# A change to a kernel

A Trainium2 kernel in raw Bass. Each change is traced through the code before it is run; then its result is given, and at the end why.

## The inputs

From the reference program:

~~~python
kernel_name = 'mk_perceiver_d2_seqx_r2_d7f2dc'
~~~

The reference program's inputs, by name, type and shape:

~~~text
x: float32 [1, 512, 512]
ctx_1024: float32 [1, 8192, 512]
mask_S2_ik0: int32 [8192]
L0_xattn_qkv_w: float32 [1536, 512]
L0_xattn_proj_w: float32 [512, 512]
L0_xattn_proj_b: float32 [512]
L0_attn_sin: float32 [2048, 32]
L0_attn_cos: float32 [2048, 32]
L0_attn_decay: float32 [16, 2, 1]
L0_attn_Wq: float32 [512, 512]
L0_attn_Wv: float32 [512, 512]
L0_attn_Wo: float32 [512, 512]
L0_attn_Wg: float32 [512, 512]
L0_attn_ln_g: float32 [512]
L0_attn_ln_b: float32 [512]
L0_ffn_w_gate: float32 [1536, 512]
L0_ffn_w_up: float32 [1536, 512]
L0_ffn_w_down: float32 [512, 1536]
L1_xattn_Wq: float32 [512, 512]
L1_xattn_Wkv: float32 [64, 512]
L1_xattn_Wc: float32 [512, 512]
L1_attn_W_in: float32 [2320, 512]
L1_attn_conv_w: float32 [1280, 4]
L1_attn_conv_b: float32 [1280]
L1_attn_dt_bias: float32 [16]
L1_attn_A_log: float32 [16]
L1_attn_D: float32 [16]
L1_attn_norm_w: float32 [1024]
L1_attn_W_out: float32 [512, 1024]
L1_ffn_w1: float32 [2048, 512]
L1_ffn_conv_w: float32 [2048, 1, 3]
L1_ffn_conv_b: float32 [2048]
L1_ffn_w2: float32 [512, 2048]
~~~

## The kernel

This version passes the check below. Parts that the changes do not touch are left out, as marked.

~~~python
from contextlib import ExitStack
import concourse.bass as bass
from concourse import mybir
F32 = mybir.dt.float32
F16 = mybir.dt.float16
BF16 = mybir.dt.bfloat16
I32 = mybir.dt.int32
U32 = mybir.dt.uint32
ALU = mybir.AluOpType
ACT = mybir.ActivationFunctionType
AX = mybir.AxisListType
RMAX = bass.bass_isa.ReduceOp.max
RADD = bass.bass_isa.ReduceOp.add
P = 128
D = 512
DT = D // P
N = 512
NT = N // P
M = 8192
MT = M // P
CH = 4
# ... lines 22 to 39 left out
F1T = FF1 // P
NEG = -1e30
Q_SCALE = float(D // 8) ** -0.5
def layout(v, np):
    def arr(name):
        return np.asarray(v[name])
    def blocks32(w):
        o, i = w.shape
        return w.reshape(o // QB, QB, i // P, P // QB, QB).transpose(3, 1, 2, 0, 4).reshape(P, (i // P) * o)
    def columns(x):
        return x.reshape(-1, P).T
    ctx = arr("ctx_1024")[0]
    qkv = arr("L0_xattn_qkv_w")
    wkv = arr("L1_xattn_Wkv")
    w_in = arr("L1_attn_W_in")
    out = {
        "x": arr("x")[0],
        "ctx": ctx,
        "ctxT": ctx.T.reshape(DT, P, NCH, CH * P).transpose(2, 1, 0, 3),
        "mask": arr("mask_S2_ik0").reshape(MT, P).T,
        "wq0": qkv[:D], "wk0": qkv[D:2 * D], "wvT0": qkv[2 * D:].T,
        "projT0": arr("L0_xattn_proj_w").T, "projb0": arr("L0_xattn_proj_b"),
        "lam": columns(np.repeat(arr("L0_attn_decay")[:, 1, 0], D // 16)),
        "lng": columns(arr("L0_attn_ln_g")), "lnb": columns(arr("L0_attn_ln_b")),
        "WvT": arr("L0_attn_Wv").T, "WqT": arr("L0_attn_Wq").T, "WgT": arr("L0_attn_Wg").T,
        "WoT": arr("L0_attn_Wo").T,
        "ffnB": np.concatenate([blocks32(arr("L0_ffn_w_" + n)).reshape(P, 4, FF0) for n in ("up", "gate", "down")],
                               axis=1).transpose(1, 0, 2),
        "Wq1T": arr("L1_xattn_Wq").T,
        "Wk1T": np.tile(wkv[:DH].T, (1, P // DH)), "Wv1T": wkv[DH:].T,
        "Wc1T": arr("L1_xattn_Wc").T,
        "WinT": w_in.T,
        "convw": arr("L1_attn_conv_w").reshape(CVT, P, 4).transpose(1, 0, 2), "convb": columns(arr("L1_attn_conv_b")),
        "dtb": arr("L1_attn_dt_bias"), "alog": arr("L1_attn_A_log"), "ssmd": arr("L1_attn_D"),
# ... lines 74 to 84 stand in the diff
            return ctx.enter_context(nc.sbuf_tensor(name, shape, dt))
        def sem(name):
            return ctx.enter_context(nc.semaphore(name))
        X = sb("X", [P, NT, D], F32)
        XN = sb("XN", [P, NT, D], F32)
        XT = sb("XT", [P, DT, N], F32)
        IDENT = sb("IDENT", [P, P], F32)
        ONES = sb("ONES", [P, P], F32)
        MEANW = sb("MEANW", [P, P], F32)
        UPPER = sb("UPPER", [P, P], F32)
        IDENTB = sb("IDENTB", [P, P], BF16)
        FUTUREB = sb("FUTUREB", [P, P], BF16)
        ZROW = sb("ZROW", [1, D], F16)
        MASKI = sb("MASKI", [P, MT], I32)
        MASK = sb("MASK", [P, MT], F32)
        W_RECIP = sb("W_RECIP", [P, 8], F32)
        W_MEAN = sb("W_MEAN", [P, 2], F32)
        MASKC = sb("MASKC", [P, 2, CH], F32)
# ... lines 103 to 137 left out
        small_in = sem("small_in")
        x_in = sem("x_in")
        mask_in = sem("mask_in")
        bias_in = sem("bias_in")
        x_done = sem("x_done")
        out_psum = sem("out_psum")
        ln_stats = sem("ln_stats")
        ln_var = sem("ln_var")
        ln_std = sem("ln_std")
        ln_rstd = sem("ln_rstd")
        ln_xn = sem("ln_xn")
        xt_psum = sem("xt_psum")
        xt_ready = sem("xt_ready")
        dve_order = sem("dve_order")
        settled = sem("settled")
        act_order = sem("act_order")
        pool_order = sem("pool_order")
# ... lines 155 to 161 stand in the diff
                dve.bn_stats(STATS[:, t, :], X[:, t, :]).then_inc(ln_stats, 1)
            dve.wait_ge(ln_stats, NT * (stage + 1))
            for t in range(NT):
                dve.bn_aggr(MV[:, t, :], STATS[:, t, :]).then_inc(ln_var, 1)
            dve.wait_ge(ln_std, stage + 1)
            dve.reciprocal(RSTD[:, :], STD[:, :]).then_inc(ln_rstd, 1)
            dve.wait_ge(ln_rstd, stage + 1)
            for t in range(NT):
                ins = dve.tensor_scalar(XN[:, t, :], X[:, t, :], MV[:, t, 0:1], RSTD[:, t:t + 1],
                                        ALU.subtract, ALU.mult)
                if finish:
                    ins.then_inc(ln_xn, 1)
                else:
# ... lines 175 to 192 stand in the diff
        class Order:
            def __init__(self, eng, s):
                self.eng, self.s, self.n = eng, s, 0
            def add(self, n):
                self.n += n
            def __call__(self, ins):
                self.n += 1
                ins.then_inc(self.s, 1)
                self.eng.wait_ge(self.s, self.n)
            def note(self, ins):
                self.n += 1
                ins.then_inc(self.s, 1)
            def wait(self):
                self.eng.wait_ge(self.s, self.n)
        ST = view(0, [MT, N])
        CR = view(128 * K, [2, CH, 512])
        CHI = view(144 * K, [2, CH, 512], F16)
# ... lines 210 to 256 left out
        def s0_sp(sp):
# ... lines 258 to 261 left out
            with sp.Fori(0, PAIRS) as i:
                for b in range(2):
                    sp.wait_ge(s0_hi, i * 2 + b + 1)
                    sp.wait_ge(s0_lo, i * 2 + b + 1)
                    sp.dma_start(CR[:, b], a["ctxT"][i * 2 + b]).then_inc(s0_chunk[b], 16)
# ... lines 267 to 270 left out
            with sp.Fori(0, PAIRS) as i:
                for b in range(2):
                    sp.wait_ge(s0_c_hi, (i * 2 + b) * CH + 1)
                    sp.wait_ge(s0_c_lo, (i * 2 + b) * CH + 1)
                    sp.dma_start(CR[:, b], ctx_rows[i * 2 + b]).then_inc(s0_row[b], 16)
            sp.wait_ge(pe_marks, PE_MARK["s0_close"])
            sp.dma_start(BIAS, a["projb0"].partition_broadcast(P)).then_inc(bias_in, 16)
            s1_loads(sp)
            s2_loads(sp)
# ... lines 280 to 286 left out
            link(pool.tensor_copy(IDENTB[:, :], IDENT[:, :]))
            link(pool.memset(FUTUREB[:, :], 0.0))
            link(pool.affine_select(out=FUTUREB[:, :], in_=FUTUREB[:, :], compare_op=ALU.is_ge, fill=NEG,
                                    base=0, pattern=[[1, P]], channel_multiplier=-1))
            link(pool.memset(MEANW[:, :], 1.0 / D))
            link(pool.memset(EPSC[:, :], EPS))
            link(pool.memset(ZROW[:, :], 0.0))
            pool.sem_inc(s0_hi, AHEAD_SPLIT)
            pool.sem_inc(s0_lo, AHEAD_SPLIT)
            for s in (s0_scores, s0_c_hi, s0_c_lo, s0_pv):
                pool.sem_inc(s, AHEAD_TILES)
            pool.sem_inc(s0_copied, AHEAD_BANK)
            pool.sem_inc(pool_marks, 1)
            pool.sem_inc(pool_marks, 1)
        def s0_pool(pool, link):
            with pool.Fori(0, PAIRS) as i:
                for b in range(2):
# ... lines 304 to 309 stand in the diff
            pool.wait_ge(s0_max, MT + 1)
            link(pool.partition_all_reduce(COLMAX, RUNMAX, P, RMAX))
            pool.wait_ge(s0_copied, MT + AHEAD_BANK)
            pool.wait_ge(dve_marks, DVE_MARK["s0_mask"])
            with pool.Fori(0, PAIRS) as i:
                for b in range(2):
                    c = i * 2 + b
                    for j in range(CH):
                        pool.tensor_tensor(ST[:, c * CH + j, :], ST[:, c * CH + j, :], COLMAX,
                                           ALU.subtract).then_inc(s0_shift, 1)
                        if j == 0:
# ... lines 321 to 327 stand in the diff
            for c in range(DT):
                act.wait_ge(s0_wqk_psum, c + 1)
                act.copy(WQK[:, c, :], PS[:, 4 + c, :]).then_inc(s0_wqk, 1)
            transpose_x_act(act, 0)
            for c in range(DT):
                act.wait_ge(s0_q_psum, c + 1)
                act.activation(QHI[:, c, :], PS[:, c, :], ACT.Copy, scale=Q_SCALE).then_inc(s0_q_hi, 1)
            with act.Fori(0, PAIRS) as i:
                for b in range(2):
                    for j in range(CH):
                        k = (i * 2 + b) * CH + j
                        act.wait_ge(s0_scores, k + 1 + AHEAD_TILES)
                        act.activation(ST[:, k, :], PS[:, b * CH + j, :], ACT.Copy).then_inc(s0_copied, 1)
            with act.Fori(0, PAIRS) as i:
                for b in range(2):
                    c = i * 2 + b
                    for j in range(CH):
# ... lines 345 to 349 left out
                        settle(act)
# ... lines 351 to 356 left out
        def s0_dve(dve, link):
# ... lines 358 to 374 left out
            with dve.Fori(0, PAIRS) as i:
                for b in range(2):
                    c = i * 2 + b
                    dve.wait_ge(s0_c_lo, c * CH + 1)
                    dve.tensor_copy(MASKC[:, b, :], MASK[:, bass.ds(c * CH, CH)]).then_inc(s0_maskc, 1)
                    dve.wait_ge(s0_maskc, c + 1)
                    dve.wait_ge(s0_pv, c * CH + 1)
                    for j in range(CH):
                        k = c * CH + j
                        dve.wait_ge(s0_c_hi, k + 1 + AHEAD_TILES)
                        dve.scalar_tensor_tensor(out=CLO[:, b, j, :], in0=CR[:, b, j, :],
                                                 scalar=MASKC[:, b, j:j + 1], in1=CHI[:, b, j, :],
# ... lines 387 to 402 left out
            for t in range(NT):
                dve.wait_ge(out_psum, t + 1)
                dve.tensor_tensor(X[:, t, :], PS[:, t, :], X[:, t, :], ALU.add).then_inc(x_done, 1)
        def s0_pe(pe):
# ... lines 407 to 413 left out
            pe.wait_ge(xt_ready, DT)
# ... lines 415 to 422 left out
            with pe.Fori(0, PAIRS) as i:
                for b in range(2):
# ... lines 425 to 427 left out
                    for j in range(CH):
# ... lines 429 to 432 left out
                        for e in range(DT):
                            pe.matmul(bank, CHI[:, b, e, cols], QHI[:, e, :], start=(e == 0), stop=False)
                            pe.matmul(bank, CHI[:, b, e, cols], QLO[:, e, :], start=False, stop=False)
# ... lines 436 to 441 left out
            with pe.Fori(0, PAIRS) as i:
                for b in range(2):
                    for j in range(CH):
# ... lines 445 to 449 left out
                        for t in range(NT):
                            cols = slice(t * P, (t + 1) * P)
                            pe.matmul(PS[:, t, :], PHI[:, j, cols], CHI[:, b, j, :], start=False, stop=False)
                            pe.matmul(PS[:, t, :], PHI[:, j, cols], CLO[:, b, j, :], start=False, stop=False)
                            ins = pe.matmul(PS[:, t, :], PLO[:, j, cols], CHI[:, b, j, :], start=False, stop=False)
# ... lines 455 to 470 left out
            for t in range(NT):
                for c in range(DT):
                    ins = pe.matmul(PS[:, t, :], WVT[:, c, t * P:(t + 1) * P], Z[:, c, :],
                                    start=(c == 0), stop=(c == DT - 1))
                ins.then_inc(out_psum, 1)
        RW = view(18 * K, [4, DT, D])
        STATE = view(50 * K, [DT, N])
        SQ = STATE
        Y = view(58 * K, [DT, N])
        GATE = view(66 * K, [DT, N])
        RSTDB = view(74 * K, [N])
        WABS = view(0, [2, 2048])
        LAM, LNG, LNB = SM[:, 0:DT], SM[:, DT:2 * DT], SM[:, 2 * DT:3 * DT]
        s1_proj = sem("s1_proj")
        s1_state = sem("s1_state")
        s1_y = sem("s1_y")
        s1_gate = sem("s1_gate")
        s1_cent = sem("s1_cent")
# ... lines 489 to 498 stand in the diff
            for dst, name in ((LAM, "lam"), (LNG, "lng"), (LNB, "lnb")):
                sp.dma_start(dst, a[name]).then_inc(w_in[1], 16)
        def s1_pool(pool, link):
            scale_pieces(pool, 0, 10)
# ... lines 503 to 509 stand in the diff
            transpose_x_act(act, 1)
            for e in range(DT):
                for r in (2 * e, 2 * e + 1):
                    act.wait_ge(raw_in[r % 2], 16 * (r // 2 + 1))
                    act.activation(WABS[:, r % 2, :], WABS[:, r % 2, :], ACT.Abs,
                                   accum_out=COLS[:, 48 + r:49 + r]).then_inc(s1_abs, 1)
                add_round(act, 3 + e)
                if e < DT - 1:
                    for r in (2 * e + 2, 2 * e + 3):
                        act.wait_ge(s1_abs, r - 1)
                        act.dma_start(WABS[:, r % 2, :], a["w12"][r]).then_inc(raw_in[r % 2], 16)
                act.wait_ge(s1_proj, 3 * e + 3)
                act.activation(GATE[:, e, :], PS[:, (3 * e + 2) % 8, :], ACT.Silu).then_inc(s1_gate, 1)
            add_round(act, 7)
            for e in range(DT):
                act.wait_ge(s1_cent, e + 1)
# ... lines 526 to 528 left out
        def s1_dve(dve, link):
# ... lines 530 to 541 left out
            dve.wait_ge(s1_y, DT)
            dve.wait_ge(pe_marks, PE_MARK["s1_mean"])
            for e in range(DT):
                dve.tensor_tensor(Y[:, e, :], Y[:, e, :], PS[:, 4, :], ALU.subtract).then_inc(s1_cent, 1)
            dve.wait_ge(act_marks, ACT_MARK["s1_std"])
            dve.reciprocal(RSTDB, RSTDB).then_inc(dve_marks, 1)
            dve.wait_ge(dve_marks, DVE_MARK["s1_rstd"])
            dve.wait_ge(s1_gate, DT)
            for e in range(DT):
                link(dve.scalar_tensor_tensor(out=Y[:, e, :], in0=Y[:, e, :], scalar=LNG[:, e:e + 1], in1=RSTDB,
                                              op0=ALU.mult, op1=ALU.mult))
                dve.scalar_tensor_tensor(out=Y[:, e, :], in0=Y[:, e, :], scalar=LNB[:, e:e + 1], in1=GATE[:, e, :],
                                         op0=ALU.add, op1=ALU.mult).then_inc(s1_mod, 1)
            requantise(dve, link, 9)
            dve.wait_ge(pool_marks, POOL_MARK["s1_wall"])
            link(dve.tensor_reduce(W_MEAN[:, :], COLS[:, 56:64].rearrange("p (w n) -> p w n", w=2), AX.X, ALU.add))
            link(dve.tensor_scalar(W_MEAN[:, :], W_MEAN[:, :], 1.0 / (FF1 * D), 1e-5, ALU.mult, ALU.max))
# ... lines 559 to 569 stand in the diff
                    g = 3 * e + n
                    if g >= 8:
                        pe.wait_ge((s1_state, s1_y, s1_gate)[(g - 8) % 3], (g - 8) // 3 + 1)
                    for c in range(DT):
                        ins = pe.matmul(PS[:, g % 8, :], RW[:, n, c, e * P:(e + 1) * P], XT[:, c, :],
                                        start=(c == 0), stop=(c == DT - 1))
                    ins.then_inc(s1_proj, 1)
            pe.wait_ge(s1_y, DT)
            pe.wait_ge(s1_gate, DT)
            for e in range(DT):
                ins = pe.matmul(PS[:, 4, :], MEANW[:, :], Y[:, e, :], start=(e == 0), stop=(e == DT - 1))
            ins.then_inc(pe_marks, 1)
            for e in range(DT):
                pe.wait_ge(s1_sq, e + 1)
                ins = pe.matmul(PS[:, 5, :], MEANW[:, :], SQ[:, e, :], start=(e == 0), stop=(e == DT - 1))
            ins.then_inc(pe_marks, 1)
            pe.wait_ge(s1_mod, DT)
            for t in range(NT):
# ... lines 588 to 590 left out
                ins.then_inc(out_psum, 1)
# ... lines 592 to 618 left out
        s2_mag = sem("s2_mag")
        s2_tmag = sem("s2_tmag")
        s2_all = sem("s2_all")
        s2_up_psum = sem("s2_up_psum")
        s2_up = sem("s2_up")
        s2_gt_psum = sem("s2_gt_psum")
        s2_gt = sem("s2_gt")
        s2_gt_r = sem("s2_gt_r")
        s2_gt_q = sem("s2_gt_q")
        s2_up_q = sem("s2_up_q")
        s2_sg = sem("s2_sg")
        s2_sg_r = sem("s2_sg_r")
        s2_p_r = sem("s2_p_r")
        s2_h_r = sem("s2_h_r")
        s2_hid = sem("s2_hid")
        def s2_loads(sp):
            for p in range(PIECES):
# ... lines 636 to 644 stand in the diff
                w = FRAW[:, p % 4, :].rearrange("p (k s) -> p k s", s=QB)
                link(dve.tensor_reduce(BSC[:, p, :], w, AX.X, ALU.max, apply_absolute_value=True))
                link(dve.tensor_scalar(BSC[:, p, :], BSC[:, p, :], 1.0 / 7.0, 1e-12, ALU.mult, ALU.max))
                dve.reciprocal(BRC[:, p, :], BSC[:, p, :]).then_inc(s2_brc, 1)
            if p >= 2:
                p -= 2
                w = FRAW[:, p % 4, :].rearrange("p (k s) -> p k s", s=QB)
                dve.wait_ge(s2_rounded, p + 1)
                link(dve.scalar_tensor_tensor(out=w, in0=w, scalar=ROUND,
                                              in1=BSC[:, p, :].unsqueeze(2).to_broadcast([P, NBLK, QB]),
                                              op0=ALU.subtract, op1=ALU.mult))
                dve.transpose(FWP[:, p, :], FRAW[:, p % 4, :]).then_inc(s2_w, 1)
        def scale_pieces(pool, start, end):
            for p in range(start, end):
                w = FRAW[:, p % 4, :].rearrange("p (k s) -> p k s", s=QB)
                pool.wait_ge(s2_brc, p + 1)
                pool.tensor_tensor(w, w, BRC[:, p, :].unsqueeze(2).to_broadcast([P, NBLK, QB]),
# ... lines 662 to 667 left out
        def s2_pool(pool, link):
# ... lines 669 to 680 left out
        def s2_act(act, link):
# ... lines 682 to 703 left out
        def s2_dve(dve, link):
# ... lines 705 to 754 left out
                dve.tensor_reduce(TILE_MAG[:, 0, k:k + 1], tiles(GT, k), AX.XY, ALU.max,
                                  apply_absolute_value=True).then_inc(s2_tmag, 1)
            dve.wait_ge(s2_tmag, 2 * F0T + SLICES)
            dve.tensor_reduce(AM[:, 3:4], TILE_MAG[:, 0, 0:SLICES], AX.X, ALU.max).then_inc(s2_mag, 1)
            scale_of(3)
            for k in range(SLICES):
                dve.wait_ge(s2_p_r, k + 1)
                dve.wait_ge(s2_up_q, k + 1)
                link(dve.scalar_tensor_tensor(out=tiles(GT, k), in0=tiles(GT, k), scalar=ROUND, in1=tiles(UP, k),
                                              op0=ALU.subtract, op1=ALU.mult))
                dve.tensor_reduce(TILE_MAG[:, 1, k:k + 1], tiles(GT, k), AX.XY, ALU.max,
                                  apply_absolute_value=True).then_inc(s2_tmag, 1)
            dve.wait_ge(s2_tmag, 2 * F0T + 2 * SLICES)
            dve.tensor_reduce(AM[:, 4:5], TILE_MAG[:, 1, 0:SLICES], AX.X, ALU.max).then_inc(s2_mag, 1)
            scale_of(4, last=3)
            for k in range(SLICES):
                dve.wait_ge(s2_h_r, k + 1)
# ... lines 772 to 782 stand in the diff
                    pe.wait_ge(s2_up, g - 3)
                    pe.wait_ge(s2_gt, g - 3)
                for w, bank, done in ((UPW, (2 * g) % 8, s2_up_psum), (GTW, (2 * g + 1) % 8, s2_gt_psum)):
                    for c in range(DT):
                        ins = pe.matmul(PS[:, bank, :], w[:, c, g * P:(g + 1) * P], XT[:, c, :],
                                        start=(c == 0), stop=(c == DT - 1))
                    ins.then_inc(done, 1)
            pe.wait_ge(s2_w, PIECES)
            for g in range(F0T):
                pe.wait_ge(s2_hid, g // PER + 1)
                for t in range(NT):
                    ins = pe.matmul(PS[:, t, :], GT[:, g, t * P:(t + 1) * P], DNW[:, g, :],
                                    start=(g == 0), stop=(g == F0T - 1))
                    if g == F0T - 1:
                        ins.then_inc(out_psum, 1)
        W12B = view(53 * K, [8, 2048], BF16)
        WQ1 = view(86 * K, [DT, D])
# ... lines 800 to 857 left out
        def s3_sp(sp):
# ... lines 859 to 865 left out
            with sp.Fori(0, PAIRS) as i:
                for b in range(2):
                    sp.wait_ge(s3_hi, i * 2 + b + 1)
                    sp.wait_ge(s3_lo, i * 2 + b + 1)
                    sp.dma_start(CR3[:, b], a["ctxT"][i * 2 + b]).then_inc(s3_chunk[b], 16)
                sp.wait_ge(x_done, NT * 3)
                sp.wait_ge(s3_clip, i + 1)
                sp.dma_start(TRAW, a["w12"][i]).then_inc(s3_piece, 16)
            s4_loads(sp)
        def s3_pool(pool, link):
            pool.sem_inc(s3_hi, AHEAD_SPLIT)
            pool.sem_inc(s3_lo, AHEAD_SPLIT)
            pool.sem_inc(s3_clip, 1)
            pool.sem_inc(s3_scores, AHEAD_TILES)
            pool.sem_inc(s3_idx, AHEAD_BANK)
            pool.sem_inc(pool_marks, 1)
            pool.wait_ge(s2_gt_psum, F0T)
            with pool.Fori(0, PAIRS) as i:
                for b in range(2):
# ... lines 885 to 890 stand in the diff
            pool.wait_ge(x_done, NT * 3)
            pool.iota(FROM_END, pattern=[[-CH * P, NCH], [0, NT]], base=M, channel_multiplier=0).then_inc(pool_marks, 1)
            pool.wait_ge(dve_marks, DVE_MARK["s3_memidx"])
            for t in range(NT):
                pool.indirect_dma_start(out=MEM[:, t, :], out_offset=None, in_=a["ctx"],
                                        in_offset=bass.IndirectOffsetOnAxis(ap=MEMIDX[:, t:t + 1], axis=0)
                                        ).then_inc(s3_mem, 16)
            for u in range(UNITS):
                pool.wait_ge(s3_rs, u + 1)
                pool.tensor_scalar(PB[:, u % 6, :], PB[:, u % 6, :], RS3[:, u:u + 1], 1.0,
                                   ALU.mult, ALU.mult).then_inc(s3_pn, 1)
        def s3_act(act, link):
            layernorm_act(act, 3)
            transpose_x_act(act, 3)
            for e in range(DT):
                act.wait_ge(s3_q_psum, e + 1)
                act.copy(QHI3[:, e, :], PS[:, 4 + e, :]).then_inc(s3_q_hi, 1)
# ... lines 908 to 934 left out
        def s3_dve(dve, link):
# ... lines 936 to 939 left out
            with dve.Fori(0, PAIRS) as i:
                for b in range(2):
                    c = i * 2 + b
                    for t in range(NT):
                        dve.wait_ge(s3_scores, c * CH + t + 1 + AHEAD_TILES)
                        settle(dve)
                        dve.max(TOP8[:, b, t, :], PS[:, b * CH + t, :]).then_inc(s3_max, 1)
                    for t in range(NT):
                        dve.wait_ge(s3_max, c * CH + t + 1)
                        settle(dve)
# ... lines 950 to 968 left out
            dve.tensor_copy(MKT, PS[:, 4, :]).then_inc(s3_kv, 1)
            dve.tensor_copy(MVAL.rearrange("p a b -> p (a b)"), PS[:, 5, 0:NT * DH]).then_inc(s3_kv, 1)
            def turn(u):
                h, t = u // NT, u % NT
                dve.wait_ge(s3_pt_psum, u + 1)
                if h >= 2:
                    dve.wait_ge(s3_pv, h - 1)
                dve.tensor_copy(PTB[:, h % 2, :, t * P:(t + 1) * P],
                                PS[:, 4 + u % 2, :].rearrange("p (m l) -> p m l", m=NT)).then_inc(s3_pt[0], 1)
            for u in range(UNITS + LAG):
                if u < UNITS:
                    dve.wait_ge(s3_logits, u + 1)
                    dve.tensor_reduce(NMAX[:, u:u + 1], PS[:, u % 4, :], AX.X, ALU.max,
                                      negate=True).then_inc(s3_nmax, 1)
                if 1 <= u <= UNITS:
                    dve.wait_ge(s3_p, u)
                    dve.reciprocal(RS3[:, u - 1:u], RS3[:, u - 1:u]).then_inc(s3_rs, 1)
# ... lines 986 to 996 stand in the diff
                    ins = pe.matmul(PS[:, 4 + e, :], WQ1[:, c, e * P:(e + 1) * P], XT[:, c, :],
                                    start=(c == 0), stop=(c == DT - 1))
                ins.then_inc(s3_q_psum, 1)
            pe.wait_ge(s3_q_lo, DT)
            pe.wait_ge(s3_qs, DT)
            with pe.Fori(0, PAIRS) as i:
                for b in range(2):
                    c = i * 2 + b
                    pe.wait_ge(s3_hi, c + 1 + AHEAD_SPLIT)
                    pe.wait_ge(s3_lo, c + 1 + AHEAD_SPLIT)
                    for t in range(NT):
                        pe.wait_ge(s3_idx, c * CH + t + 1)
                        bank = PS[:, b * CH + t, :]
                        cols = slice(t * P, (t + 1) * P)
                        for e in range(DT):
                            pe.matmul(bank, QHI3[:, e, cols], CHI3[:, b, e, :], start=(e == 0), stop=False)
# ... lines 1013 to 1064 left out
            for t in range(NT):
# ... lines 1066 to 1068 left out
                ins.then_inc(out_psum, 1)
# ... lines 1070 to 1107 left out
        s4_decay_psum = sem("s4_decay_psum")
        s4_decay = sem("s4_decay")
        s4_mix = sem("s4_mix")
        s4_wdtx = sem("s4_wdtx")
        s4_intra = sem("s4_intra")
        s4_inter = sem("s4_inter")
        s4_add = sem("s4_add")
        s4_state = sem("s4_state")
        s4_hs = sem("s4_hs")
        s4_ys = sem("s4_ys")
        s4_ms = sem("s4_ms")
        s4_yn = sem("s4_yn")
        s4_yt_psum = sem("s4_yt_psum")
        s4_yt = sem("s4_yt")
        def heads(v, n=SSM_H):
            return v.rearrange("p (h c) -> p h c", h=n)
        def s4_loads(sp):
# ... lines 1125 to 1137 stand in the diff
            transpose_x_act(act, 4)
            act.wait_ge(dve_marks, DVE_MARK["s4_dtb"])
            link(act.activation(DTE, DTV, ACT.Abs))
            link(act.activation(DTE, DTE, ACT.Exp, scale=-1.0))
            act.wait_ge(small_in, 6 * 16)
            link(act.activation(ALOG, ALOG, ACT.Exp))
            act.activation(DTE, DTE, ACT.Ln, bias=1.0).then_inc(act_marks, 1)
            for g in range(CVT + 2):
                if g < CVT:
                    act.wait_ge(s4_conv_psum, g + 1)
                    act.copy(XBC[:, g, 3:], PS[:, g % 4, :]).then_inc(s4_conv_in, 1)
                if g >= 2:
                    act.wait_ge(s4_conv, g - 1)
                    act.activation(CV[:, g - 2, :], CV[:, g - 2, :], ACT.Silu).then_inc(s4_cv, 1)
            for g in range(2 * NT):
                act.wait_ge(s4_z_psum, g + 1)
                act.activation(ZG[:, g // 2, (g % 2) * 512:(g % 2 + 1) * 512], PS[:, 4 + g % 2, :],
# ... lines 1155 to 1176 left out
        def s4_dve(dve, link):
# ... lines 1178 to 1221 left out
                dve.wait_ge(s4_read, q + 1)
                dve.wait_ge(s4_intra, q + 1)
                link(dve.tensor_tensor(YS[:, q, :], PS[:, 0:2, :].rearrange("p a b -> p (a b)"), YS[:, q, :], ALU.add))
                if q:
                    dve.wait_ge(s4_inter, q)
                    link(dve.tensor_tensor(heads(TMP), PS[:, 4:6, :].rearrange("p a (h c) -> p (a h) c", c=SSM_P),
                                           ELA[:, 0, :].unsqueeze(2).to_broadcast([P, SSM_H, SSM_P]), ALU.mult))
                    link(dve.tensor_tensor(YS[:, q, :], YS[:, q, :], TMP, ALU.add))
                dve.wait_ge(s4_z, 2 * q + 2)
                dve.tensor_tensor(YS[:, q, :], YS[:, q, :], ZG[:, q, :], ALU.mult).then_inc(s4_ys, 1)
                dve.wait_ge(s4_hs, q + 1)
                link(dve.tensor_tensor(heads(HS), heads(HS), ELA[:, 2, :].unsqueeze(2).to_broadcast([P, SSM_H, SSM_P]),
                                       ALU.mult))
                dve.wait_ge(s4_state, q + 1)
                dve.tensor_tensor(HS, HS, PS[:, 6:8, :].rearrange("p a b -> p (a b)"), ALU.add).then_inc(s4_hs, 1)
            dve.wait_ge(act_marks, ACT_MARK["s4_rms"])
            link(dve.reciprocal(RMS, RMS))
# ... lines 1239 to 1249 stand in the diff
                    ins = pe.matmul(PS[:, 6, t * SSM_H:(t + 1) * SSM_H], XT[:, c, t * P:(t + 1) * P],
                                    WIN[:, c, PROJ - SSM_H:PROJ], start=(c == 0), stop=(c == DT - 1))
            ins.then_inc(pe_marks, 1)
            for g in range(CVT):
                if g >= 4:
                    pe.wait_ge(s4_conv_in, g - 3)
                for c in range(DT):
                    ins = pe.matmul(PS[:, g % 4, :], WIN[:, c, SSM_I + g * P:SSM_I + (g + 1) * P], XT[:, c, :],
                                    start=(c == 0), stop=(c == DT - 1))
                ins.then_inc(s4_conv_psum, 1)
            for g in range(2 * NT):
                if g >= 2:
                    pe.wait_ge(s4_z, g - 1)
                t, half = g // 2, g % 2
                for c in range(DT):
                    ins = pe.matmul(PS[:, 4 + half, :], XT[:, c, t * P:(t + 1) * P],
                                    WIN[:, c, half * 512:(half + 1) * 512], start=(c == 0), stop=(c == DT - 1))
# ... lines 1267 to 1312 left out
            for t in range(NT):
# ... lines 1314 to 1316 left out
                ins.then_inc(out_psum, 1)
        W1B = view(53 * K, [DT, FF1], BF16)
        W2B = view(69 * K, [F1T, D], BF16)
        XQT = view(85 * K, [DT, N], BF16)
        HT = view(89 * K, [F1T, N + 2])
        CO = view(122 * K, [F1T, N])
        HQ = view(154 * K, [F1T, N], BF16)
        ROWSC = view(170 * K, [N])
        AMX = view(172 * K, [N])
        AMB = view(174 * K, [N])
        HSC = view(176 * K, [N])
        FCW = view(0, [F1T, 3])
        FCB = view(1 * K, [F1T])
        HABS = view(2 * K, [2, N])
        XCL = COLS[:, 0:4]
        XSC = COLS[:, 4:8]
        XINV = COLS[:, 8:12]
        OSC = COLS[:, 20:24]
        s5_h_psum = sem("s5_h_psum")
        s5_h = sem("s5_h")
        s5_conv = sem("s5_conv")
        s5_silu = sem("s5_silu")
        s5_habs = sem("s5_habs")
# ... lines 1340 to 1350 stand in the diff
            pool.partition_all_reduce(AMB, AMX, P, RMAX).then_inc(pool_marks, 1)
# ... lines 1352 to 1358 stand in the diff
                act.activation(CO[:, g, :], CO[:, g, :], ACT.Silu).then_inc(s5_silu, 1)
                act.wait_ge(s5_silu, g + 1)
                if g >= 2:
                    act.wait_ge(s5_mag, g)
                act.activation(HABS[:, g % 2, :], CO[:, g, :], ACT.Abs).then_inc(s5_habs, 1)
        def s5_dve(dve, link):
            layernorm_dve(dve, 5, link, finish=False)
            link.wait()
            link(dve.tensor_reduce(XCL, XN[:, :, :], AX.X, ALU.max, apply_absolute_value=True))
            link(dve.tensor_scalar(XCL, XCL, 1e-5, None, ALU.max))
            link(dve.reciprocal(XSC, XCL))
            link(dve.tensor_scalar(XSC, XSC, 127.0, None, ALU.mult))
            for t in range(NT):
                link(dve.tensor_scalar(XN[:, t, :], XN[:, t, :], XSC[:, t:t + 1], ROUND, ALU.mult, ALU.add))
                dve.tensor_scalar(XN[:, t, :], XN[:, t, :], ROUND, None, ALU.subtract).then_inc(ln_xn, 1)
            dve.tensor_scalar(XINV, XCL, 1.0 / 127.0, W_MEAN[:, 0:1], ALU.mult, ALU.mult).then_inc(dve_marks, 1)
            dve.wait_ge(w_in[5], 32)
# ... lines 1376 to 1384 left out
            for g in range(F1T):
                dve.wait_ge(s5_h_psum, g + 1)
                dve.tensor_tensor(HT[:, g, 1:N + 1], PS[:, g % 8, :], ROWSC, ALU.mult).then_inc(s5_h, 1)
                dve.wait_ge(s5_h, g + 1)
                link(dve.tensor_scalar(CO[:, g, :], HT[:, g, 0:N], FCW[:, g, 0:1], FCB[:, g:g + 1], ALU.mult, ALU.add))
                link(dve.scalar_tensor_tensor(out=CO[:, g, :], in0=HT[:, g, 1:N + 1], scalar=FCW[:, g, 1:2],
                                              in1=CO[:, g, :], op0=ALU.mult, op1=ALU.add))
                dve.scalar_tensor_tensor(out=CO[:, g, :], in0=HT[:, g, 2:N + 2], scalar=FCW[:, g, 2:3],
                                         in1=CO[:, g, :], op0=ALU.mult, op1=ALU.add).then_inc(s5_conv, 1)
                if g:
                    magnitude(g - 1)
            magnitude(F1T - 1)
            dve.wait_ge(pool_marks, POOL_MARK["s5_amb"])
            dve.tensor_scalar(AMB, AMB, 1e-5, None, ALU.max).then_inc(dve_marks, 1)
            dve.wait_ge(dve_marks, DVE_MARK["s5_amb2"])
            link(dve.reciprocal(HSC, AMB))
            link(dve.tensor_scalar(HSC, HSC, 127.0, None, ALU.mult))
            for g in range(F1T):
                link(dve.tensor_tensor(CO[:, g, :], CO[:, g, :], HSC, ALU.mult))
                dve.tensor_scalar(HQ[:, g, :], CO[:, g, :], ROUND, ROUND, ALU.add, ALU.subtract).then_inc(s5_hq, 1)
# ... lines 1405 to 1411 stand in the diff
            transpose_x_pe(pe, 5)
            pe.wait_ge(dve_marks, DVE_MARK["s5_xinv"])
            for t in range(NT):
# ... lines 1415 to 1421 stand in the diff
                if g >= 8:
                    pe.wait_ge(s5_h, g - 7)
                for c in range(DT):
                    ins = pe.matmul(PS[:, g % 8, :], W1B[:, c, g * P:(g + 1) * P], XQT[:, c, :],
                                    start=(c == 0), stop=(c == DT - 1))
                ins.then_inc(s5_h_psum, 1)
            pe.wait_ge(dve_marks, DVE_MARK["s5_amb2"])
            for t in range(NT):
                ins = pe.matmul(PS[:, 4, t:t + 1], AMB[0:1, t * P:(t + 1) * P], ONES[0:1, 0:1], start=True, stop=True)
            ins.then_inc(pe_marks, 1)
            pe.wait_ge(s5_hq, F1T)
            for t in range(NT):
                for g in range(F1T):
# ... lines 1435 to 1441 stand in the diff
        PE_PARTS = [s0_pe, s1_pe, s2_pe, s3_pe, s4_pe, s5_pe]
        out_done = sem("out_done")
        block = ctx.enter_context(nc.Block())
# ... lines 1445 to 1478 stand in the diff
    import concourse.bacc as bacc
    from concourse import mybir as mb
    from concourse.bass_utils import run_bass_kernel_spmd
    nc = bacc.Bacc("TRN2", target_bir_lowering=False, num_devices=1)
    arrays, aps = {}, {}
    for name, value in layout(inputs, np).items():
        value = np.ascontiguousarray(value)
        arrays[f"in_{name}"] = value
        aps[name] = nc.dram_tensor(f"in_{name}", value.shape, mb.dt.from_np(value.dtype), kind="ExternalInput").ap()
    out = nc.dram_tensor("out_latents", (N, D), F32, kind="ExternalOutput").ap()
    perceiver_kernel(nc, aps, out)
    r = run_bass_kernel_spmd(nc, [arrays], core_ids=[0])
    return r.results[0]["out_latents"].reshape(1, N, D)
~~~

## The check

Each version is built for the chip and then run in the instruction-level simulator with its race detector on. The run must end, and the outputs must be finite and agree with the reference within bounds. A version can fail by a data race, a semaphore race, a deadlock, NaN or inf, wrong values, a read of memory that it has not written, or a refusal by the build. The simulator fills memory that was never written with NaN and refuses most reads of bytes that still belong to an earlier tile.

## Change 1, to the kernel above

~~~diff
--- before.py
+++ after.py
@@ -74,11 +74,11 @@
         "normw": columns(arr("L1_attn_norm_w")), "WoutT": arr("L1_attn_W_out").T,
         "w12": np.concatenate([arr("L1_ffn_w1").T.reshape(DT, P, FF1),
                                arr("L1_ffn_w2").T.reshape(4, F1T // 4, P, D).transpose(0, 2, 1, 3).reshape(4, P, FF1)]),
-        "w1T": arr("L1_ffn_w1").T, "fconvw": arr("L1_ffn_conv_w").reshape(F1T, P, 3).transpose(1, 0, 2),
-        "fconvb": columns(arr("L1_ffn_conv_b")), "w2T": arr("L1_ffn_w2").T,
+        "fconvw": arr("L1_ffn_conv_w").reshape(F1T, P, 3).transpose(1, 0, 2),
+        "fconvb": columns(arr("L1_ffn_conv_b")),
     }
     return out
-def perceiver_kernel(nc, a, out, stages=6, first=0):
+def perceiver_kernel(nc, a, out, stages=6):
     ctx = ExitStack()
     with ctx:
         def sb(name, shape, dt):
@@ -155,7 +155,6 @@
         def settle(eng):
             eng.sem_inc(settled, 1)
         def layernorm_dve(dve, stage, link, finish=True):
-            stage -= first
             if stage:
                 dve.wait_ge(x_done, NT * stage)
             for t in range(NT):
@@ -175,18 +174,15 @@
                     ins.then_inc(dve_order, 1)
                     link.add(1)
         def layernorm_act(act, stage):
-            stage -= first
             act.wait_ge(ln_var, NT * (stage + 1))
             act.activation(STD[:, :], MV[:, :, 1], ACT.Sqrt, bias=EPSC[:, 0:1]).then_inc(ln_std, 1)
         def transpose_x_pe(pe, stage):
-            stage -= first
             pe.wait_ge(ln_xn, NT * (stage + 1))
             for c in range(DT):
                 for t in range(NT):
                     ins = pe.transpose(PS[:, c, t * P:(t + 1) * P], XN[:, t, c * P:(c + 1) * P], IDENT[:, :])
                 ins.then_inc(xt_psum, 1)
         def transpose_x_act(act, stage):
-            stage -= first
             for c in range(DT):
                 act.wait_ge(xt_psum, DT * stage + c + 1)
                 act.copy(XT[:, c, :], PS[:, c, :]).then_inc(xt_ready, 1)
@@ -304,6 +300,7 @@
                     c = i * 2 + b
                     pool.wait_ge(s0_chunk[b], i * 16 + 16)
                     pool.wait_ge(s0_scores, c * CH + 1)
+                    settle(pool)
                     pool.tensor_scalar(CHI[:, b], CR[:, b], 1.0, 0.0, ALU.mult, ALU.add).then_inc(s0_hi, 1)
                     pool.wait_ge(s0_hi, c + 1 + AHEAD_SPLIT)
                     pool.tensor_tensor(CLO[:, b], CR[:, b], CHI[:, b], ALU.subtract).then_inc(s0_lo, 1)
@@ -321,7 +318,8 @@
                             pool.wait_ge(s0_row[b], i * 16 + 16)
                             pool.wait_ge(s0_maskc, c + 1)
                             pool.wait_ge(s0_pv, c * CH + 1)
-                        pool.tensor_scalar(CHI[:, b, j, :], CR[:, b, j, :], MASKC[:, b, j:j + 1], 0.0,
+                        settle(pool)
+                    pool.tensor_scalar(CHI[:, b, j, :], CR[:, b, j, :], MASKC[:, b, j:j + 1], 0.0,
                                            ALU.mult, ALU.add).then_inc(s0_c_hi, 1)
         def s0_act(act, link):
             layernorm_act(act, 0)
@@ -489,10 +487,6 @@
         s1_sq = sem("s1_sq")
         s1_mod = sem("s1_mod")
         s1_abs = sem("s1_abs")
-        def s1_sp(sp):
-            if first == 1:
-                s1_loads(sp)
-                s2_loads(sp)
         def s1_loads(sp):
             for n, name in enumerate(("WvT", "WqT", "WgT", "WoT")):
                 sp.dma_start(RW[:, n], a[name].rearrange("(t p) c -> p t c", p=P)).then_inc(w_in[1], 16)
@@ -503,7 +497,7 @@
             pool.wait_ge(s1_abs, 8)
             pool.partition_all_reduce(COLS[:, 56:64], COLS[:, 48:56], P, RADD).then_inc(pool_marks, 1)
         def s1_act(act, link):
-            act.wait_ge(x_done, NT * (1 - first))
+            act.wait_ge(x_done, NT * 1)
             for r in range(2):
                 act.dma_start(WABS[:, r, :], a["w12"][r]).then_inc(raw_in[r], 16)
             layernorm_act(act, 1)
@@ -559,11 +553,11 @@
             dve.reciprocal(W_RECIP[:, :].rearrange("p (w n) -> p w n", w=2),
                            W_MEAN[:, :].unsqueeze(2).to_broadcast([P, 2, 4])).then_inc(dve_marks, 1)
             for t in range(NT):
-                dve.wait_ge(out_psum, NT * (1 - first) + t + 1)
+                dve.wait_ge(out_psum, NT * 1 + t + 1)
                 dve.tensor_tensor(X[:, t, :], PS[:, t, :], X[:, t, :], ALU.add).then_inc(x_done, 1)
         def s1_pe(pe):
             transpose_x_pe(pe, 1)
-            pe.wait_ge(xt_ready, DT * (2 - first))
+            pe.wait_ge(xt_ready, DT * 2)
             pe.wait_ge(w_in[1], 7 * 16)
             for e in range(DT):
                 for n in range(3):
@@ -636,9 +630,6 @@
                 if p >= 4:
                     sp.wait_ge(s2_w, p - 3)
                 sp.dma_start(FRAW[:, p % 4, :], a["ffnB"][p]).then_inc(s2_raw[p % 4], 16)
-        def s2_sp(sp):
-            if first == 2:
-                s2_loads(sp)
         def requantise(dve, link, p):
             if p < PIECES:
                 dve.wait_ge(s2_raw[p % 4], 16 * (p // 4 + 1))
@@ -772,11 +763,11 @@
                 dve.tensor_scalar(tiles(GT, k), tiles(GT, k), ROUND, SC[:, 4:5], ALU.subtract,
                                   ALU.mult).then_inc(s2_hid, 1)
             for t in range(NT):
-                dve.wait_ge(out_psum, NT * (2 - first) + t + 1)
+                dve.wait_ge(out_psum, NT * 2 + t + 1)
                 dve.tensor_tensor(X[:, t, :], PS[:, t, :], X[:, t, :], ALU.add).then_inc(x_done, 1)
         def s2_pe(pe):
             transpose_x_pe(pe, 2)
-            pe.wait_ge(xt_ready, DT * (3 - first))
+            pe.wait_ge(xt_ready, DT * 3)
             pe.wait_ge(s2_w, 8)
             for g in range(F0T):
                 if g >= 4:
@@ -885,6 +876,7 @@
                     c = i * 2 + b
                     pool.wait_ge(s3_chunk[b], i * 16 + 16)
                     pool.wait_ge(s3_scores, c * CH + 1)
+                    settle(pool)
                     pool.tensor_scalar(CHI3[:, b], CR3[:, b], 1.0, 0.0, ALU.mult, ALU.add).then_inc(s3_hi, 1)
                     pool.wait_ge(s3_hi, c + 1 + AHEAD_SPLIT)
                     pool.tensor_tensor(CLO3[:, b], CR3[:, b], CHI3[:, b], ALU.subtract).then_inc(s3_lo, 1)
@@ -986,11 +978,11 @@
                 if u >= LAG and (u - LAG) % 2 == 0:
                     turn(u - LAG)
             for t in range(NT):
-                dve.wait_ge(out_psum, NT * (3 - first) + t + 1)
+                dve.wait_ge(out_psum, NT * 3 + t + 1)
                 dve.tensor_tensor(X[:, t, :], PS[:, 4 + t, :], X[:, t, :], ALU.add).then_inc(x_done, 1)
         def s3_pe(pe):
             transpose_x_pe(pe, 3)
-            pe.wait_ge(xt_ready, DT * (4 - first))
+            pe.wait_ge(xt_ready, DT * 4)
             pe.wait_ge(w_in[3], 64)
             for e in range(DT):
                 for c in range(DT):
@@ -1125,13 +1117,13 @@
             sp.dma_start(WIN, a["WinT"].rearrange("(t p) c -> p t c", p=P)).then_inc(w_in[4], 16)
             sp.dma_start(WOUT, a["WoutT"].rearrange("(t p) c -> p t c", p=P)).then_inc(w_in[4], 16)
         def s4_sp(sp):
-            sp.wait_ge(x_done, NT * (4 - first))
+            sp.wait_ge(x_done, NT * 4)
             for dst, name in ((CONVW, "convw"), (CONVB, "convb"), (NORMW, "normw")):
                 sp.dma_start(dst, a[name]).then_inc(small_in, 16)
             for dst, name in ((DTB, "dtb"), (ALOG, "alog"), (SSMD, "ssmd")):
                 sp.dma_start(dst, a[name].partition_broadcast(P)).then_inc(small_in, 16)
         def s4_pool(pool, link):
-            pool.wait_ge(x_done, NT * (4 - first))
+            pool.wait_ge(x_done, NT * 4)
             pool.memset(XBC[:, :, 0:3], 0.0).then_inc(pool_marks, 1)
         def s4_act(act, link):
             layernorm_act(act, 4)
@@ -1239,11 +1231,11 @@
             for q in range(NT):
                 dve.tensor_scalar(YS[:, q, :], YS[:, q, :], RMS[:, q:q + 1], None, ALU.mult).then_inc(s4_yn, 1)
             for t in range(NT):
-                dve.wait_ge(out_psum, NT * (4 - first) + t + 1)
+                dve.wait_ge(out_psum, NT * 4 + t + 1)
                 dve.tensor_tensor(X[:, t, :], PS[:, 4 + t, :], X[:, t, :], ALU.add).then_inc(x_done, 1)
         def s4_pe(pe):
             transpose_x_pe(pe, 4)
-            pe.wait_ge(xt_ready, DT * (5 - first))
+            pe.wait_ge(xt_ready, DT * 5)
             pe.wait_ge(w_in[4], 2 * 16)
             for t in range(NT):
                 for c in range(DT):
@@ -1340,11 +1332,11 @@
         s5_mag = sem("s5_mag")
         s5_hq = sem("s5_hq")
         def s5_sp(sp):
-            sp.wait_ge(x_done, NT * (5 - first))
+            sp.wait_ge(x_done, NT * 5)
             sp.dma_start(FCW, a["fconvw"]).then_inc(w_in[5], 16)
             sp.dma_start(FCB, a["fconvb"]).then_inc(w_in[5], 16)
         def s5_pool(pool, link):
-            pool.wait_ge(x_done, NT * (5 - first))
+            pool.wait_ge(x_done, NT * 5)
             pool.memset(HT[:, :, 0:1], 0.0)
             pool.memset(HT[:, :, N + 1:N + 2], 0.0).then_inc(pool_marks, 1)
             pool.wait_ge(s5_mag, F1T + 1)
@@ -1352,7 +1344,7 @@
         def s5_act(act, link):
             layernorm_act(act, 5)
             for c in range(DT):
-                act.wait_ge(xt_psum, DT * (5 - first) + c + 1)
+                act.wait_ge(xt_psum, DT * 5 + c + 1)
                 act.copy(XQT[:, c, :], PS[:, c, :]).then_inc(xt_ready, 1)
             for g in range(F1T):
                 act.wait_ge(s5_conv, g + 1)
@@ -1405,7 +1397,7 @@
             dve.wait_ge(pe_marks, PE_MARK["s5_col_psum"])
             link(dve.tensor_scalar(OSC, PS[:, 4, 0:NT], 1.0 / 127.0, W_MEAN[:, 1:2], ALU.mult, ALU.mult))
             for t in range(NT):
-                dve.wait_ge(out_psum, NT * (5 - first) + t + 1)
+                dve.wait_ge(out_psum, NT * 5 + t + 1)
                 dve.scalar_tensor_tensor(out=X[:, t, :], in0=PS[:, t, :], scalar=OSC[:, t:t + 1], in1=X[:, t, :],
                                          op0=ALU.mult, op1=ALU.add).then_inc(x_done, 1)
         def s5_pe(pe):
@@ -1415,7 +1407,7 @@
                 ins = pe.matmul(PS[:, 4, t * P:(t + 1) * P], XINV[:, t:t + 1].to_broadcast([P, P]), IDENT[:, :],
                                 start=True, stop=True)
             ins.then_inc(pe_marks, 1)
-            pe.wait_ge(xt_ready, DT * (6 - first))
+            pe.wait_ge(xt_ready, DT * 6)
             pe.wait_ge(s3_tern, 8)
             pe.wait_ge(dve_marks, DVE_MARK["s5_row"])
             for g in range(F1T):
@@ -1435,7 +1427,7 @@
                     ins = pe.matmul(PS[:, t, :], HQ[:, g, t * P:(t + 1) * P], W2B[:, g, :],
                                     start=(g == 0), stop=(g == F1T - 1))
                 ins.then_inc(out_psum, 1)
-        SP_PARTS = [s0_sp, s1_sp, s2_sp, s3_sp, s4_sp, s5_sp]
+        SP_PARTS = [s0_sp, (lambda *a: None), (lambda *a: None), s3_sp, s4_sp, s5_sp]
         POOL_PARTS = [s0_pool, s1_pool, s2_pool, s3_pool, s4_pool, s5_pool]
         ACT_PARTS = [s0_act, s1_act, s2_act, s3_act, s4_act, s5_act]
         DVE_PARTS = [s0_dve, s1_dve, s2_dve, s3_dve, s4_dve, s5_dve]
@@ -1445,34 +1437,34 @@
         @block.sync
         def _(sp):
             sp.dma_start(X[:, :, :], a["x"].rearrange("(t p) c -> p t c", p=P)).then_inc(x_in, 16)
-            for part in SP_PARTS[first:stages]:
+            for part in SP_PARTS[:stages]:
                 part(sp)
-            sp.wait_ge(x_done, NT * (stages - first))
+            sp.wait_ge(x_done, NT * stages)
             sp.dma_start(out.rearrange("(t p) c -> p t c", p=P), X[:, :, :]).then_inc(out_done, 16)
             sp.wait_ge(out_done, 16)
         @block.gpsimd
         def _(pool):
             link = Order(pool, pool_order)
             setup_pool(pool, link)
-            for part in POOL_PARTS[first:stages]:
+            for part in POOL_PARTS[:stages]:
                 part(pool, link)
         @block.scalar
         def _(act):
             link = Order(act, act_order)
             act.wait_ge(pool_marks, POOL_MARK["const_ready"])
-            for part in ACT_PARTS[first:stages]:
+            for part in ACT_PARTS[:stages]:
                 part(act, link)
         @block.vector
         def _(dve):
             link = Order(dve, dve_order)
             dve.wait_ge(x_in, 16)
             dve.wait_ge(pool_marks, POOL_MARK["const_ready"])
-            for part in DVE_PARTS[first:stages]:
+            for part in DVE_PARTS[:stages]:
                 part(dve, link)
         @block.tensor
         def _(pe):
             pe.wait_ge(pool_marks, POOL_MARK["const_ready"])
-            for part in PE_PARTS[first:stages]:
+            for part in PE_PARTS[:stages]:
                 part(pe)
 def kernel(**inputs):
     import numpy as np
~~~

### Trace

1. The hunks, in order.
   - `layout` loses the keys "w1T" and "w2T". `perceiver_kernel` loses `first=0`.
   - `layernorm_dve`, `layernorm_act`, `transpose_x_pe` and `transpose_x_act` lose `stage -= first`. They touch ln_stats, ln_var, ln_std, ln_rstd, ln_xn, xt_psum and x_done counts.
   - First loop of `s0_pool`: `settle(pool)` is added before the CHI split (semaphore settled).
   - Second loop of `s0_pool`: `settle(pool)` is added after the `if j == 0:` block. The `pool.tensor_scalar(CHI[:, b, j, :], ...)` that increments s0_c_hi moves left by one level.
   - `s1_sp` and `s2_sp` are removed, with lambdas in `SP_PARTS`.
   - Waits on x_done, out_psum, xt_ready and xt_psum in stages 1 to 5 change `(n - first)` to `n`.
   - `s3_pool`: `settle(pool)` is added before the CHI3 split.
   - The block slices change `[first:stages]` to `[:stages]`, and the last SP wait becomes `NT * stages`.

2. Do the counts move when `first` goes? The call is `perceiver_kernel(nc, aps, out)`, so `first` was 0 and `stages` is 6. Stage 1 out_psum: `NT * (1 - 0) + t + 1` = 5..8, now `NT * 1 + t + 1` = 5..8. Stage 5 transposes: `DT * 5 + c + 1` = 21..24 both times. The final SP wait is 24 both times. The slices `[0:6]` and `[:6]` are the same list. All equal.

3. Is any load lost with `s1_sp` and `s2_sp`? Each body was guarded by `first == 1` or `first == 2`, both false. `s0_sp` still calls `s1_loads(sp)` and `s2_loads(sp)`. The lambda takes `*a`, whose local name shadows nothing outside it. Closed.

4. Does anything still read `a["w1T"]` or `a["w2T"]`? The printed FFN weight loads are `a["w12"][r]` and `a["w12"][i]`. `s5_sp` loads only fconvw and fconvb. No printed line uses the two dropped names, and some lines are left out, so nothing more rests on this.

5. Can the added `settle(pool)` meet a wait? It runs `eng.sem_inc(settled, 1)`. The printed lines already call it from ACT and DVE, and no printed line waits on settled. It releases no consumer and orders no data. In the first `s0_pool` loop its neighbours are `wait_ge(s0_scores, c * CH + 1)` before and the CHI write after. The s0_hi increment still hangs on the write itself. The Trainium skill's PSUM page warns that an increment on a sequencer instruction is no completion signal; here nothing takes it as one. The same holds for the CHI3 hunk.

6. The moved instruction. After the change, the body for one chunk c reads: `for j in range(CH):` shift ST with `then_inc(s0_shift, 1)`, at j == 0 the three waits, then `settle(pool)`. After the loop comes one `pool.tensor_scalar(CHI[:, b, j, :], CR[:, b, j, :], MASKC[:, b, j:j + 1], ...)` with `then_inc(s0_c_hi, 1)`. Python leaves j = CH - 1 = 3. So one chunk gives one write, CHI[:, b, 3, :], and one increment. Before, it gave four writes, j = 0..3, and four increments.

7. Who needs the four increments? In `s0_dve`: `dve.wait_ge(s0_c_hi, k + 1 + AHEAD_TILES)` with k = c * CH + j, once per j. Setup adds AHEAD_TILES to s0_c_hi by `pool.sem_inc(s, AHEAD_TILES)`. Write A for it.
   - c = 0, Pool: four shifts, the j = 0 waits (s0_row[0] at 16, s0_maskc at 1, s0_pv at 1), then the single write. s0_c_hi becomes A + 1.
   - c = 0, DVE: MASKC[:, 0] is copied and s0_maskc becomes 1. At j = 0 the wait is A + 1, met. At j = 1 the wait is A + 2, not met.
   
8. Can Pool reach its next increment while DVE stands at A + 2? Pool at c = 1, j = 0 issues its shift, then passes `pool.wait_ge(s0_row[b], i * 16 + 16)` if the row chunk arrived, and then meets `pool.wait_ge(s0_maskc, c + 1)`, which is 2. The second s0_maskc increment comes from `dve.tensor_copy(MASKC[:, b, :], ...)` in DVE's c = 1 body. That stands after DVE's whole c = 0 loop over j, behind the wait for A + 2. Each queue issues in program order, so DVE cannot reach it.

9. Does another printed line raise s0_c_hi or s0_maskc? s0_c_hi is raised by setup and by the moved instruction only. s0_maskc is raised by the MASKC copy only. The value of A cancels: the credit is on both sides. The cycle is therefore Pool on s0_maskc >= 2, DVE on s0_c_hi >= A + 2, for every timing. Even without the cycle the last tile would ask for A + 64 (k = 63) against A + 16 given over 16 chunks.

10. Is a fault met before the stop? DVE at j = 0 reads CHI[:, 0, 0, :] as in1. The second pass never writes it, so it holds the fp16 split from the first loop's chunk with b = 0. It was written, by an earlier Pool instruction, and the Pool increment DVE waited for comes after further waits on s0_hi-era work. So there is no NaN and no unwritten read. MASKC[:, 0, 3] is ordered by s0_maskc >= 1. CR[:, 0] arrives before s0_row[0] reaches 16. The product for tile 0 would be wrong, but it never leaves SBUF or PSUM for an output.

11. Could SP overwrite CR under DVE? SP's c = 2 load writes CR[:, 0] after s0_c_hi and s0_c_lo reach 2 * CH + 1 = 9. The credit A is unprinted. With A = 8, s0_c_hi would already be 9 after Pool's c = 0, and s0_c_lo, also credited, would be 9 after one DVE tile. In that case SP could reload CR[:, 0] while DVE still has tiles 1 to 3 to read. But DVE is stopped before issuing those reads. Tile 0's read is complete when it raises s0_c_lo. Pool's read of CR[:, 0, 3] completed with its own increment. No overlapping access is actually issued from the printed lines.

12. Weighing. The stage and loader hunks change no count, and the settle hunks feed no wait. The de-indented Pool write starves s0_c_hi after one tile and closes a two-engine cycle in chunk 0 to 1, certain on every schedule. Stale values would follow only if execution went on. The forecast is a hang in the second stage-0 pass.

Verdict before the run: it deadlocks (chance of passing: 2 in 100).

### Result

The version deadlocked.

~~~text
DeadlockException: Deadlock detected!
simulate(): machine quiescent with 6 timeline(s) still parked — deadlock:
  Core 0: DVE waits for PL, PL waits for DVE.
  The program has branches, so an instruction said to be still to come may never run.
  Core 0: DVE is stuck at I-1895 (TensorScalarPtr, kernel.py:383): s0_c_hi (Sem150) is 6 and must be >= 7. PL I-343 (TensorScalarPtr, kernel.py:322) adds 1 on each pass of its loop, and PL is stuck in that loop at I-358; 1 more instruction would add to it.
  Core 0: PL is stuck at I-358 (RegisterAlu, just before kernel.py:315): s0_maskc (Sem153) is 1 and must be >= 2. DVE I-1866 (TensorCopy, kernel.py:377) adds 1 on each pass of its loop, and DVE is stuck in that loop at I-1895; 1 more instruction would add to it.
  Core 0: SP is stuck at I-100 (EventSemaphore, just before kernel.py:271): s0_c_hi (Sem150) is 6 and must be >= 9. PL I-343 (TensorScalarPtr, kernel.py:322) adds 1 on each pass of its loop, and PL is stuck in that loop at I-358; 1 more instruction would add to it.
  Core 0: ACT is stuck at I-5865 (FusedRegOps, just before kernel.py:345): s0_shift (Sem145) is 5 and must be >= 6. PL I-292 (TensorTensor, kernel.py:315) adds 1 on each pass of its loop, and PL is stuck in that loop at I-358; 7 more instructions would add to it.
  Core 0: PE is stuck at I-3786 (EventSemaphore, just before kernel.py:450): s0_c_hi (Sem150) is 6 and must be >= 7. PL I-343 (TensorScalarPtr, kernel.py:322) adds 1 on each pass of its loop, and PL is stuck in that loop at I-358; 1 more instruction would add to it.
~~~

## Trying a fix

Steps 7 and 8 found this cycle: DVE lacks `s0_c_hi` 7 (it is 6), Pool lacks `s0_maskc` 2 (it is 1). The de-indented `pool.tensor_scalar` set it off. The repair must give one masked `CHI` write and increment per `j`; the added `settle(pool)` can stay.

~~~diff
--- before.py
+++ after.py
@@ -320,5 +320,5 @@
                             pool.wait_ge(s0_pv, c * CH + 1)
                         settle(pool)
-                    pool.tensor_scalar(CHI[:, b, j, :], CR[:, b, j, :], MASKC[:, b, j:j + 1], 0.0,
+                        pool.tensor_scalar(CHI[:, b, j, :], CR[:, b, j, :], MASKC[:, b, j:j + 1], 0.0,
                                            ALU.mult, ALU.add).then_inc(s0_c_hi, 1)
         def s0_act(act, link):
~~~

Back inside the loop over `j`, the write covers all four tiles of a chunk and raises `s0_c_hi` four times, so DVE finishes chunk 0 and raises `s0_maskc` to 2. The remaining additions are the `settle(pool)` calls; they only add to `settled`, on which no printed line waits. The residual risk is a left-out use of `settled`, or of the dropped weight names `w1T` and `w2T`. It weighs little. Chance of passing: 95 in 100.

The patched version passed the check.

The run confirms that one `CHI` write and one `s0_c_hi` increment per `j` remove the deadlock. It was not run on a chip. The patch cures the fault with no added order: it takes back only the lost indentation and keeps every other hunk, the per-tile `settle(pool)` included. None of those hunks was tested alone, and no printed line shows another place to mend.

## Why change 1 failed

The rule comes from the code's counts and program order: before a producer waits on a later step of its consumer, the semaphore must be able to reach, credits and other engines' increments included, every count that the consumer waits for ahead of that step. A total that stays short stops the consumer even without such a wait back. Before the change, the write inside the `j` loop gave four increments per chunk, so DVE could finish a chunk. The Trainium skill's page "Debugging Trainium Hangs" names an unsatisfiable set of waits as a usual cause, so a chip would hang too (not run).

The trace in hindsight. Steps 6 to 8 decided it and hold: one write and one increment per chunk, DVE short at k = 1, Pool short of `s0_maskc` 2. Step 7 named only DVE as a consumer; the message shows PE and SP waiting on `s0_c_hi` as well. It also fixes the credit left as A: 6 - 1 = 5.

Step 11 tried 8 for that unprinted constant. With 5, SP's wait for 9 is not met at 6, so SP does not reload `CR[:, 0]` for chunk 2, and that doubt is settled. Step 12 puts stale values off to a run that goes on. But DVE stopped at k = 1, so it had already used the old `CHI[:, 0, 0, :]` for tile 0, as step 10 describes. Step 3's remark on the lambda holds only outside it: inside, `*a` hides the kernel's `a`, which the body `None` never reads. Step 4's list of the printed FFN weight loads leaves out `a["ffnB"][p]`, which uses neither dropped name. It could not see the left-out lines for "w1T" and "w2T". The failing version was built and simulated up to the deadlock, and the patched version passed without those keys, so no lookup that the build makes needs them. The patched version differs from the failing one in a single line, so the rest of the change passed along with it, though no hunk was run alone.

To carry over. When an edit beside a loop shifts the indentation of an instruction that carries `then_inc`, recount its increments per outer trip and compare them with each consumer's wait formula. Then check whether the producer's next trip waits on that same consumer.
